# Causal multi-head attention, then a gated feed-forward block, with layer normalisations

A Trainium2 kernel in raw Bass for eight cores, and a series of changes to it. Each change is traced through the code, then its result is given.

Each core handles half of one sequence's query blocks: eight passes of two heads each run 68 score steps. PE fills `sps`, Scalar applies `Exp` into a rotating `pt` buffer, Vector multiplies in the masks, and PE accumulates the values into `ops`. A generator interleaves the next pass's projections and the norm bound used as softmax bias, and finished units are normalised through a reciprocal that travels through DRAM. The output projection, residual and first layer normalisation follow per 128-token tile, with `ybf` holding the normalised tile until `turn` transposes it into `x1T`. The gated feed-forward and second normalisation then run in four groups. Order comes from hand-counted semaphores, one each for PE, Vector and Scalar and separate ones for the DMA streams; many buffers share SBUF bytes with buffers of an earlier phase.

## The inputs

The reference program's inputs, by name, type and shape, before any split over the cores:

~~~text
L0_attn_x: float32 [4, 4096, 1024]
L0_attn_Wq: float32 [1024, 1024]
L0_attn_Wk: float32 [1024, 1024]
L0_attn_Wv: float32 [1024, 1024]
L0_attn_Wo: float32 [1024, 1024]
L0_ffn_w_gate: int32 [3072, 1024]
L0_ffn_w_up: int32 [3072, 1024]
L0_ffn_w_down: int32 [1024, 3072]
~~~

## The kernel

This version passes the check below.

~~~python
import numpy as np
import ml_dtypes
from contextlib import ExitStack
import concourse.bass as bass
import concourse.mybir as mybir
from concourse.bass_utils import run_bass_kernel_spmd
F32 = mybir.dt.float32
BF16 = mybir.dt.bfloat16
I32 = mybir.dt.int32
AF = mybir.ActivationFunctionType
AX = mybir.AxisListType
ALU = mybir.AluOpType
SBUF_BASE = 16512
FULL_CFG = dict(D=1024, NH=16, DH=64, HID=3072, T=4096, B=4,
                SCALE=0.125, QSCALE=1.0 / 127.0, EPS=1e-5)
def _own_blocks(cfg, parity):
    return [2 * j + parity for j in range(cfg["T"] // 256)]
def _key_blocks(cfg, parity):
    out = []
    for g in range(cfg["T"] // 1024):
        out += [8 * g + 2 * j + parity for j in range(4)]
        out += [8 * g + 2 * j + 1 - parity for j in range(4)]
    return out
def preload_table_set(nc, set_name):
    from concourse.hw_specs import get_activation_tables
    names = list(get_activation_tables(nc.m.arch))
    idx = names.index(set_name)
    return nc.scalar.add_instruction(mybir.InstLoadActFuncSet(
        name=nc.get_next_instruction_name(), act_func_set_id=idx, ins=[], outs=[]))
class Sem:
    def __init__(self, stack, nc, name):
        self.h = stack.enter_context(nc.semaphore(name))
        self.n = 0
    def inc(self, instr, k=1):
        instr.then_inc(self.h, k)
        self.n += k
        return self.n
def wait(engine, sem, value):
    if value > 0:
        engine.wait_ge(sem.h, value)
def bank_steps(g):
    steps = []
    for kb in range(8 * g):
        steps.append(([(kb, 0, 512, 0)], None))
    own, oth = 8 * g, 8 * g + 4
    for base, m in ((own, 0), (oth, 1)):
        steps.append(([(base, 0, 512, 0)], (m, 1)))
    for base, m in ((own, 0), (oth, 1)):
        steps.append(([(base + 1, 128, 384, 0), (base + 3, 384, 128, 384)], (m, 384)))
    steps.append(([(own + 2, 256, 256, 0), (oth + 2, 256, 256, 256)], (2, 256)))
    return steps
def build_program(cfg):
    D, NH, HID, T = cfg["D"], cfg["NH"], cfg["HID"], cfg["T"]
    NCH = D // 128
    NHC = HID // 128
    TOWN = T // 2
    NTS = T // 512
    NBANK = TOWN // 512
    NPASS = NH // 2
    NTT = TOWN // 128
    NWB = 4
    NPT = 4
    NOS = 3
    QS = cfg["QSCALE"]
    VW = 4 * 65
    EPS = float(cfg["EPS"])
    nc = bass.Bass("TRN2", target_bir_lowering=False, num_devices=1)
    pe, dve, act, pool, sp_q = nc.tensor, nc.vector, nc.scalar, nc.gpsimd, nc.sync
    xP = nc.dram_tensor("xP", [NTS, 128, NCH * 512], F32, kind="ExternalInput").ap()
    xtok = nc.dram_tensor("xtok", [TOWN, D], F32, kind="ExternalInput").ap()
    wqP = nc.dram_tensor("wqP", [NPASS, 128, NCH * 128], F32, kind="ExternalInput").ap()
    wkP = nc.dram_tensor("wkP", [NPASS, 128, NCH * 128], F32, kind="ExternalInput").ap()
    wvP = nc.dram_tensor("wvP", [NPASS // 2, 128, NCH * 256], F32, kind="ExternalInput").ap()
    woP = nc.dram_tensor("woP", [128, NCH * D], F32, kind="ExternalInput").ap()
    wguP = nc.dram_tensor("wguP", [NHC, 128, 2 * D], I32, kind="ExternalInput").ap()
    wdP = nc.dram_tensor("wdP", [128, NHC * D], I32, kind="ExternalInput").ap()
    maskd = nc.dram_tensor("maskd", [128, 3 * 512], BF16, kind="ExternalInput").ap()
    identd = nc.dram_tensor("identd", [128, 128], BF16, kind="ExternalInput").ap()
    selfd = nc.dram_tensor("selfd", [128, 4], F32, kind="ExternalInput").ap()
    yout = nc.dram_tensor("yout", [TOWN, D], F32, kind="ExternalOutput").ap()
    linvd = nc.dram_tensor("linvd", [NPASS * NBANK, 1024], F32, kind="Internal").ap()
    KB = 1024
    st = ExitStack()
    with st:
        def region(offset):
            at = [SBUF_BASE + offset]
            def place(name, shape, dtype):
                size = {F32: 4, BF16: 2}[dtype]
                for n in shape[1:]:
                    size *= n
                t = nc.alloc_sbuf_tensor_at(name, shape, dtype, offset=at[0])
                at[0] += (size + 31) // 32 * 32
                return t
            return place
        A0, B0, C0 = 0, 64 * KB, 112 * KB
        D0 = C0 + 58 * KB
        F0 = D0 + 28 * KB
        at_a = region(A0)
        xb = [at_a(f"xb{i}", [128, NCH * 512], BF16) for i in range(NTS)]
        at_a = region(A0)
        x1 = [at_a(f"x1_{t}", [128, D], F32) for t in range(NTT)]
        at_b = region(B0)
        ofm = at_b("ofm", [128, NCH * TOWN], BF16)
        wkb = [at_b(f"wkb{i}", [128, NCH * 128], BF16) for i in range(2)]
        wqb = [at_b(f"wqb{i}", [128, NCH * 128], BF16) for i in range(2)]
        wvb = [at_b(f"wvb{i}", [128, NCH * 256], BF16) for i in range(2)]
        at_b = region(B0 + 32 * KB)
        wob = at_b("wob", [128, NCH * D], BF16)
        at_b = region(B0)
        wd = at_b("wd", [128, NHC * D], BF16)
        at_c = region(C0)
        kbuf = [at_c(f"kbuf{i}", [128, T], BF16) for i in range(2)]
        qbuf = [at_c(f"qbuf{i}", [128, TOWN], BF16) for i in range(2)]
        vbuf = [at_c(f"vbuf{i}", [128, 32 * VW], BF16) for i in range(2)]
        at_c = region(C0)
        x1T = [at_c(f"x1T{i}", [128, NCH * 512], BF16) for i in range(4)]
        wgu = [at_c(f"wgu{i}", [128, 2 * D], BF16) for i in range(NWB)]
        ybf = [at_c(f"ybf{i}", [128, D], BF16) for i in range(3)]
        sgb = [at_c(f"sgb{i}", [128, 512], BF16) for i in range(2)]
        at_d = region(D0)
        pt = [at_d(f"pt{i}", [128, 1024], BF16) for i in range(NPT)]
        ostg = [at_d(f"ostg{i}", [65, 1024], F32) for i in range(NOS)]
        lb = [at_d(f"lb{i}", [64, 1024], F32) for i in range(2)]
        at_d = region(D0)
        hbuf = at_d("hbuf", [128, NHC * 512], BF16)
        at_f = region(F0)
        sq = at_f("sq", [128, 2048], BF16)
        mk = at_f("mk", [128, 3 * 512], BF16)
        ident = at_f("ident", [128, 128], BF16)
        onesb = at_f("onesb", [128, 32], BF16)
        onesf = at_f("onesf", [128, 128], F32)
        self4 = at_f("self4", [128, 4], F32)
        epsc = at_f("epsc", [128, 1], F32)
        cbias = [at_f(f"cbias{i}", [128, 1], F32) for i in range(2)]
        red = at_f("red", [128, 4], F32)
        e8 = at_f("e8", [128, 8], F32)
        kq = at_f("kq", [128, 4], F32)
        lcol = [at_f(f"lcol{i}", [128, 8], F32) for i in range(4)]
        rcol = [at_f(f"rcol{i}", [128, 8], F32) for i in range(4)]
        st6 = [at_f(f"st6_{i}", [128, 12], F32) for i in range(2)]
        mv = [at_f(f"mv{t}", [128, 8], F32) for t in range(NTT)]
        s_pe = Sem(st, nc, "s_pe")
        s_dve = Sem(st, nc, "s_dve")
        s_act = Sem(st, nc, "s_act")
        s_ini = Sem(st, nc, "s_ini")
        s_xb = [Sem(st, nc, f"s_xb{i}") for i in range(NTS)]
        s_wk = [Sem(st, nc, f"s_wk{i}") for i in range(2)]
        s_wq = [Sem(st, nc, f"s_wq{i}") for i in range(2)]
        s_wv = [Sem(st, nc, f"s_wv{i}") for i in range(2)]
        s_lc = [Sem(st, nc, f"s_lc{i}") for i in range(4)]
        s_lw = [Sem(st, nc, f"s_lw{i}") for i in range(4)]
        s_lb = [Sem(st, nc, f"s_lb{i}") for i in range(2)]
        s_wo = Sem(st, nc, "s_wo")
        s_x1 = [Sem(st, nc, f"s_x1{i}") for i in range(4)]
        s_wg = [Sem(st, nc, f"s_wg{i}") for i in range(NWB)]
        s_wd = [Sem(st, nc, f"s_wd{i}") for i in range(6)]
        s_out = Sem(st, nc, "s_out")
        s_ini.inc(sp_q.dma_start(mk[:, :], maskd), 16)
        s_ini.inc(sp_q.dma_start(ident[:, :], identd), 16)
        s_ini.inc(sp_q.dma_start(self4[:, :], selfd), 16)
        dve.memset(onesb[:, :], 1.0)
        dve.memset(onesf[:, :], 1.0)
        dve.memset(epsc[:, :], EPS)
        for i in range(2):
            ones_at = vbuf[i][:, :].rearrange("p (k c) -> p k c", c=65)[:, :, 64:65]
            s_dve.inc(dve.memset(ones_at, 1.0))
        preset = s_dve.n
        preload_table_set(nc, "natural_log_exp_and_others")
        wk_at, wq_at, wv_at = {}, {}, {}
        def load_wk(p):
            wk_at[p] = s_wk[p % 2].inc(pool.dma_start(wkb[p % 2][:, :], wkP[p]), 16)
        def load_wq(p):
            wq_at[p] = s_wq[p % 2].inc(pool.dma_start(wqb[p % 2][:, :], wqP[p]), 16)
        def load_wv(v):
            wv_at[v] = s_wv[v % 2].inc(pool.dma_start(wvb[v % 2][:, :], wvP[v]), 16)
        def load_x(ts):
            s_xb[ts].inc(pool.dma_start(xb[ts][:, :], xP[ts]), 16)
        load_wk(0)
        load_x(0)
        load_wq(0)
        load_wv(0)
        for ts in range(1, NTS):
            load_x(ts)
        load_wk(1)
        load_wq(1)
        load_wv(1)
        att_ps = ExitStack()
        sps = [att_ps.enter_context(nc.psum_tensor(f"sps{i}", [128, 1024], F32))
               for i in range(2)]
        ops = att_ps.enter_context(nc.psum_tensor("ops", [65, 1024], F32))
        pp = [att_ps.enter_context(nc.psum_tensor(f"pp{i}", [128, 512], F32))
              for i in range(2)]
        pp_free = [0, 0]
        pp_turn = [0]
        def next_pp():
            i = pp_turn[0] % 2
            pp_turn[0] += 1
            return i
        k_ready, q_ready, v_ready, c_ready = {}, {}, {}, {}
        def k_group(p, ts):
            i = next_pp()
            wait(pe, s_dve, pp_free[i])
            wait(pe, s_wk[p % 2], wk_at[p])
            wait(pe, s_xb[ts], 16)
            for c in range(NCH):
                mm = pe.matmul(pp[i][:, :], wkb[p % 2][:, c * 128:(c + 1) * 128],
                               xb[ts][:, c * 512:(c + 1) * 512],
                               start=(c == 0), stop=(c == NCH - 1))
                if c < NCH - 1:
                    yield 1.0
            s_pe.inc(mm)
            wait(dve, s_pe, s_pe.n)
            s_dve.inc(dve.tensor_copy(kbuf[p % 2][:, ts * 512:(ts + 1) * 512], pp[i][:, :]))
            pp_free[i] = s_dve.n
            k_ready[p] = s_dve.n
            yield 1.0
        def q_group(p, g):
            i = next_pp()
            wait(pe, s_dve, pp_free[i])
            wait(pe, s_wq[p % 2], wq_at[p])
            wait(pe, s_xb[2 * g], 16)
            for c in range(NCH):
                mm = pe.matmul(pp[i][:, :], wqb[p % 2][:, c * 128:(c + 1) * 128],
                               xb[2 * g][:, c * 512:(c + 1) * 512],
                               start=(c == 0), stop=(c == NCH - 1))
                if c < NCH - 1:
                    yield 1.0
            s_pe.inc(mm)
            wait(dve, s_pe, s_pe.n)
            s_dve.inc(dve.tensor_scalar_mul(qbuf[p % 2][:, g * 512:(g + 1) * 512],
                                            pp[i][:, :], cfg["SCALE"]))
            pp_free[i] = s_dve.n
            q_ready[p] = s_dve.n
            yield 1.0
        def v_group(v, ts, half):
            i = next_pp()
            wait(pe, s_dve, pp_free[i])
            wait(pe, s_wv[v % 2], wv_at[v])
            wait(pe, s_xb[ts], 16)
            for b in range(2):
                t0 = (2 * half + b) * 128
                for c in range(NCH):
                    mm = pe.matmul(pp[i][:, b * 256:(b + 1) * 256],
                                   xb[ts][:, c * 512 + t0:c * 512 + t0 + 128],
                                   wvb[v % 2][:, c * 256:(c + 1) * 256],
                                   start=(c == 0), stop=(c == NCH - 1))
                    if b == 0 or c < NCH - 1:
                        yield 0.52
            s_pe.inc(mm)
            wait(dve, s_pe, s_pe.n)
            kb = ts * 4 + half * 2
            dst = vbuf[v % 2][:, kb * VW:(kb + 2) * VW].rearrange(
                "p (k c) -> p k c", c=65)[:, :, 0:64]
            src = pp[i][:, :].rearrange("p (k c) -> p k c", c=64)
            s_dve.inc(dve.tensor_copy(dst, src))
            pp_free[i] = s_dve.n
            v_ready[v] = s_dve.n
            yield 0.52
        sq_free = [0]
        sq_at = [0, 0]
        nrm_at = [0, 0, 0]
        act_c = [0]
        e8_free = [0]
        def squares(p, part):
            src = (kbuf[p % 2][:, 0:2048], kbuf[p % 2][:, 2048:4096], qbuf[p % 2][:, :])[part]
            wait(dve, s_dve, max(k_ready[p], q_ready.get(p, 0)))
            wait(dve, s_pe, sq_free[0])
            for h in range(2):
                s_dve.inc(dve.tensor_mul(sq[:, h * 1024:(h + 1) * 1024],
                                         src[:, h * 1024:(h + 1) * 1024],
                                         src[:, h * 1024:(h + 1) * 1024]))
            sq_at[0] = s_dve.n
        def norms(p, part):
            i = next_pp()
            wait(pe, s_dve, max(pp_free[i], sq_at[0], preset))
            for j in range(4):
                mm = pe.matmul(pp[i][32 * j:32 * j + 32, :], onesb[:, :],
                               sq[:, j * 512:(j + 1) * 512], start=True, stop=True)
            s_pe.inc(mm)
            sq_free[0] = s_pe.n
            wait(dve, s_pe, s_pe.n)
            s_dve.inc(dve.reduce_max(red[:, part:part + 1], pp[i][:, :], axis=AX.X))
            pp_free[i] = s_dve.n
            nrm_at[part] = s_dve.n
        def spread(p):
            wait(dve, s_ini, s_ini.n)
            wait(dve, s_dve, s_dve.n)
            wait(dve, s_pe, e8_free[0])
            s_dve.inc(dve.tensor_max(red[:, 0:1], red[:, 0:1], red[:, 1:2]))
            wait(dve, s_dve, s_dve.n)
            dve.tensor_scalar_mul(e8[:, 0:4], self4[:, :], red[:, 0:1])
            s_dve.inc(dve.tensor_scalar_mul(e8[:, 4:8], self4[:, :], red[:, 2:3]))
            sq_at[1] = s_dve.n
        def gather_max(p):
            i = next_pp()
            wait(pe, s_dve, max(pp_free[i], sq_at[1]))
            e8_free[0] = s_pe.inc(pe.matmul(pp[i][:, 0:8], onesf[:, :], e8[:, :],
                                            start=True, stop=True))
            wait(dve, s_pe, s_pe.n)
            wait(dve, s_act, act_c[0])
            s_dve.inc(dve.reduce_max(kq[:, 0:2], pp[i][:, 0:8].rearrange(
                "p (a b) -> p a b", a=2), axis=AX.X))
            pp_free[i] = s_dve.n
            sq_at[1] = s_dve.n
        def roots(p):
            wait(act, s_dve, sq_at[1])
            s_act.inc(act.activation(kq[:, 2:4], kq[:, 0:2], AF.Ln))
            wait(act, s_act, s_act.n)
            act_c[0] = s_act.inc(act.activation(kq[:, 0:2], kq[:, 2:4], AF.Exp, scale=0.5))
            wait(dve, s_act, s_act.n)
            c_ready[p] = s_dve.inc(dve.scalar_tensor_tensor(
                cbias[p % 2][:, 0:1], kq[:, 0:1], -1.0, kq[:, 1:2],
                op0=ALU.mult, op1=ALU.mult))
        def bound(p):
            squares(p, 0)
            yield 0.5
            norms(p, 0)
            squares(p, 1)
            yield 1.5
            norms(p, 1)
            squares(p, 2)
            yield 1.5
            norms(p, 2)
            spread(p)
            yield 1.5
            gather_max(p)
            yield 0.5
            roots(p)
            yield 0.0
        def together(groups, stages):
            for g in groups:
                yield from g
                cost = next(stages, None)
                if cost is not None:
                    yield cost
            for cost in stages:
                yield cost
        def proj_kq(p):
            for ts in range(NTS):
                yield from k_group(p, ts)
                if ts % 2 == 1:
                    yield from q_group(p, ts // 2)
            if p + 2 < NPASS:
                wait(pool, s_pe, s_pe.n)
                load_wk(p + 2)
                load_wq(p + 2)
        def filler(p):
            if p + 1 >= NPASS:
                return
            v = (p + 2) // 2
            yield from proj_kq(p + 1)
            groups = []
            if 2 * v < NPASS:
                lo = 0 if p % 2 == 0 else NTS // 2
                groups = [v_group(v, ts, h) for ts in range(lo, lo + NTS // 2) for h in range(2)]
            yield from together(groups, bound(p + 1))
            if p % 2 == 1 and v + 1 < NPASS // 2:
                wait(pool, s_pe, s_pe.n)
                load_wv(v + 1)
        def filler_cost(p):
            if p + 1 >= NPASS:
                return 0.0
            cost = 12 * 8 + 5.5
            if 2 * ((p + 2) // 2) < NPASS:
                cost += 8 * 16 * 0.52
            return cost
        for ts in range(NTS):
            for _ in k_group(0, ts):
                pass
            if ts % 2 == 0:
                for _ in q_group(0, ts // 2):
                    pass
            if ts < NTS - 1:
                for h in range(2):
                    for _ in v_group(0, ts, h):
                        pass
            if ts == NTS // 2:
                squares(0, 0)
            if ts == NTS // 2 + 1:
                norms(0, 0)
        wait(pool, s_pe, s_pe.n)
        load_wk(2)
        load_wq(2)
        squares(0, 1)
        for _ in v_group(0, NTS - 1, 0):
            pass
        norms(0, 1)
        squares(0, 2)
        for _ in v_group(0, NTS - 1, 1):
            pass
        norms(0, 2)
        spread(0)
        gather_max(0)
        roots(0)
        plan = []
        for p in range(NPASS):
            for g in range(NBANK):
                bs = bank_steps(g)
                for n, (segs, mask) in enumerate(bs):
                    plan.append(dict(p=p, g=g, unit=p * NBANK + g, segs=segs, mask=mask,
                                     first=(n == 0), last=(n == len(bs) - 1),
                                     opens=(g == 0 and n == 0)))
        exp_at = {}
        pt_at = {}
        pv_at = {}
        evac_at = [0]
        pending = []
        wo_ready = {}
        def scores(j):
            s = plan[j]
            p, g = s["p"], s["g"]
            buf = sps[j % 2]
            kt, qt = kbuf[p % 2], qbuf[p % 2]
            if j >= 2:
                wait(pe, s_act, exp_at[j - 2])
            if s["opens"]:
                wait(pe, s_dve, max(k_ready[p], q_ready[p]))
            for kb, q0, w, so in s["segs"]:
                for h in range(2):
                    r = slice(64 * h, 64 * h + 64)
                    mm = pe.matmul(buf[:, h * 512 + so:h * 512 + so + w],
                                   kt[r, kb * 128:kb * 128 + 128],
                                   qt[r, g * 512 + q0:g * 512 + q0 + w],
                                   start=True, stop=True)
            s_pe.inc(mm)
            wait(act, s_pe, s_pe.n)
            if s["opens"]:
                wait(act, s_dve, c_ready[p])
            exp_at[j] = s_act.inc(act.activation(pt[j % NPT][:, :], buf[:, :], AF.Exp,
                                                 bias=cbias[p % 2][:, 0:1]))
            pt_at[j] = (s_act, s_act.n)
        def masks(j):
            s = plan[j]
            if s["mask"] is None:
                return
            kind, stride = s["mask"]
            wait(dve, s_act, exp_at[j])
            if j == 0:
                wait(dve, s_ini, s_ini.n)
            t = pt[j % NPT][:, :]
            m = mk[:, kind * 512:(kind + 1) * 512]
            if stride == 1:
                tv = t.rearrange("p (h q) -> p h q", h=2)[:, :, 0:128]
                mv_ = m[:, 0:256].rearrange("p (h q) -> p h q", h=2)
                s_dve.inc(dve.tensor_mul(tv, tv, mv_))
            else:
                for h in range(2):
                    n = 512 // 128
                    tv = t[:, h * 512:(h + 1) * 512].rearrange(
                        "p (b q) -> p b q", b=n)[:, 0:n:stride // 128, :]
                    mv_ = m[:, h * 256:(h + 1) * 256].rearrange("p (b q) -> p b q", b=2)
                    s_dve.inc(dve.tensor_mul(tv, tv, mv_))
            pt_at[j] = (s_dve, s_dve.n)
        def values(j, phase):
            s = plan[j]
            p = s["p"]
            vt = vbuf[(p // 2) % 2]
            if phase == 0:
                wait(pe, pt_at[j][0], pt_at[j][1])
                if s["first"]:
                    wait(pe, s_dve, evac_at[0])
                if s["opens"]:
                    wait(pe, s_dve, v_ready[p // 2])
            else:
                wait(pe, s_pe, pv_at[j])
            flip = (phase + j) % 2
            for kb, q0, w, so in s["segs"]:
                for half in range(2):
                    h = half ^ flip
                    r = slice(64 * half, 64 * half + 64)
                    c0 = kb * VW + (2 * (p % 2) + h) * 65
                    mm = pe.matmul(ops[:, h * 512 + q0:h * 512 + q0 + w],
                                   vt[r, c0:c0 + 65],
                                   pt[j % NPT][r, h * 512 + so:h * 512 + so + w],
                                   start=(s["first"] and phase == 0),
                                   stop=(s["last"] and phase == 1),
                                   skip_group_check=True)
            pv_at[j] = s_pe.inc(mm)
        ostg_free = [0] * NOS
        lb_free = [0, 0]
        def unit_out(u, j):
            o = ostg[u % NOS]
            wait(dve, s_pe, pv_at[j])
            wait(dve, s_dve, ostg_free[u % NOS])
            evac_at[0] = s_dve.inc(dve.tensor_copy(o[:, :], ops[:, :]))
            i = u % 4
            wait(sp_q, s_dve, s_dve.n)
            s_lc[i].inc(sp_q.dma_start(lcol[i][:, :], o[64:65, :]), 16)
        def unit_recip(u):
            i = u % 4
            wait(dve, s_lc[i], s_lc[i].n)
            wait(dve, s_lw[i], s_lw[i].n)
            s_dve.inc(dve.reciprocal(rcol[i][:, :], lcol[i][:, :]))
            wait(sp_q, s_dve, s_dve.n)
            s_lw[i].inc(sp_q.dma_start(
                linvd[u:u + 1, :].rearrange("o (p f) -> (o p) f", f=8), rcol[i][:, :]), 16)
            wait(sp_q, s_lw[i], s_lw[i].n)
            k = u % 2
            wait(sp_q, s_dve, lb_free[k])
            s_lb[k].inc(sp_q.dma_start(
                lb[k][:, :], linvd[u:u + 1, :].partition_broadcast(64)), 16)
        def unit_scale(u):
            k = u % 2
            p, g = u // NBANK, u % NBANK
            o = ostg[u % NOS]
            wait(dve, s_lb[k], s_lb[k].n)
            for h in range(2):
                s_dve.inc(dve.tensor_mul(
                    ofm[64 * h:64 * h + 64, p * TOWN + g * 512:p * TOWN + g * 512 + 512],
                    o[0:64, h * 512:(h + 1) * 512], lb[k][:, h * 512:(h + 1) * 512]))
            ostg_free[u % NOS] = s_dve.n
            lb_free[k] = s_dve.n
            wo_ready[u] = s_dve.n
        def settle(now):
            while pending and pending[0][0] <= now:
                pending.pop(0)[1]()
        def x1_load(t):
            s_x1[t // 4].inc(pool.dma_start(x1[t][:, :], xtok[t * 128:(t + 1) * 128, :]), 16)
        work = filler(0)
        credit = [0.0]
        rate = [filler_cost(0) / 66.0]
        def fill(least):
            if credit[0] < least:
                return
            while credit[0] > 0:
                cost = next(work, None)
                if cost is None:
                    credit[0] = 0.0
                    return
                credit[0] -= cost
        scores(0)
        scores(1)
        NJ = len(plan)
        for j in range(NJ + 1):
            if j > 0:
                values(j - 1, 0)
            if j + 2 < NJ:
                s = plan[j + 2]
                if s["opens"]:
                    for _ in work:
                        pass
                    p = s["p"]
                    work = filler(p)
                    rate[0] = filler_cost(p) / 66.0
                    credit[0] = 0.0
                    if p == NPASS - 1:
                        wait(pool, s_pe, s_pe.n)
                        s_wo.inc(pool.dma_start(wob[:, :], woP), 16)
                scores(j + 2)
            if j < NJ:
                masks(j)
            if j > 0:
                values(j - 1, 1)
                done = plan[j - 1]
                if done["last"]:
                    u = done["unit"]
                    unit_out(u, j - 1)
                    pending.append((j + 4, lambda u=u: unit_recip(u)))
                    pending.append((j + 12, lambda u=u: unit_scale(u)))
                    pending.sort(key=lambda e: e[0])
                if done["p"] == NPASS - 1 and (j - 1) % 4 == 0:
                    t = (j - 1 - (NJ - 68)) // 4
                    if 0 <= t < NTT:
                        wait(pool, s_pe, s_pe.n)
                        x1_load(t)
            settle(j)
            credit[0] += rate[0]
            fill(2.0 if (j > 0 and plan[j - 1]["last"]) else 4.0)
        att_pe = s_pe.n
        att_act = s_act.n
        att_dve = s_dve.n
        att_ps.close()
        dps = [[st.enter_context(nc.psum_tensor(f"dps{i}_{h}", [128, 512], F32))
                for h in range(2)] for i in range(2)]
        ups = [st.enter_context(nc.psum_tensor(f"ups{i}", [128, 512], F32)) for i in range(2)]
        gps = st.enter_context(nc.psum_tensor("gps", [128, 512], F32))
        tps = st.enter_context(nc.psum_tensor("tps", [128, 1024], BF16))
        dps_free = [[(s_act, att_act)] * 2, [(s_act, att_act)] * 2]
        tps_free = [(s_dve, att_dve)]
        ybf_free = [att_pe] * 3
        ybf_at = {}
        x1T_at = {}
        def moments(t, h, ready):
            xv = x1[t][:, h * 512:(h + 1) * 512]
            wait(dve, s_dve, ready)
            s_dve.inc(dve.bn_stats(st6[t % 2][:, 6 * h:6 * h + 6], xv))
        def mean_var(t):
            m = mv[t]
            wait(dve, s_dve, s_dve.n)
            s_dve.inc(dve.bn_aggr(m[:, 0:2], st6[t % 2][:, :]))
            wait(dve, s_dve, s_dve.n)
            return s_dve.inc(dve.tensor_scalar_mul(m[:, 4:5], m[:, 0:1], -1.0))
        def rstd_shift(t, ready):
            m = mv[t]
            wait(act, s_dve, ready)
            s_act.inc(act.activation(m[:, 5:6], m[:, 1:2], AF.Ln, bias=epsc[:, 0:1]))
            wait(act, s_act, s_act.n)
            s_act.inc(act.activation(m[:, 2:3], m[:, 5:6], AF.Exp, scale=-0.5))
            wait(act, s_act, s_act.n)
            s_act.inc(act.activation(m[:, 3:4], m[:, 4:5], AF.Identity, scale=m[:, 2:3]))
            wait(act, s_act, s_act.n)
        def out_proj(t):
            g, i = t // 4, t % 2
            if t % 4 == 0:
                wait(pe, s_dve, max(wo_ready[p * NBANK + g] for p in range(NPASS)))
                if t == 0:
                    wait(pe, s_wo, s_wo.n)
            for h in range(2):
                wait(pe, dps_free[i][h][0], dps_free[i][h][1])
                for kc in range(NCH):
                    mm = pe.matmul(dps[i][h][:, :],
                                   ofm[:, kc * TOWN + t * 128:kc * TOWN + t * 128 + 128],
                                   wob[:, kc * D + h * 512:kc * D + h * 512 + 512],
                                   start=(kc == 0), stop=(kc == NCH - 1))
                s_pe.inc(mm)
                wait(dve, s_pe, s_pe.n)
                if h == 0:
                    wait(dve, s_x1[t // 4], s_x1[t // 4].n)
                xv = x1[t][:, h * 512:(h + 1) * 512]
                s_dve.inc(dve.tensor_add(xv, dps[i][h][:, :], xv))
                dps_free[i][h] = (s_dve, s_dve.n)
                moments(t, h, s_dve.n)
            ready = mean_var(t)
            rstd_shift(t, ready)
            wait(act, s_pe, ybf_free[t % 3])
            ybf_at[t] = s_act.inc(act.activation(ybf[t % 3][:, :], x1[t][:, :], AF.Identity,
                                                 bias=mv[t][:, 3:4], scale=mv[t][:, 2:3]))
        def turn(t):
            g, k = t // 4, t % 4
            wait(pe, s_act, ybf_at[t])
            wait(pe, tps_free[0][0], tps_free[0][1])
            for c in range(NCH):
                mm = pe.transpose(tps[:, c * 128:(c + 1) * 128],
                                  ybf[t % 3][:, c * 128:(c + 1) * 128], ident[:, :])
            ybf_free[t % 3] = s_pe.inc(mm)
            wait(act, s_pe, s_pe.n)
            dst = x1T[g][:, :].rearrange("p (c q) -> p c q", c=NCH)[:, :, k * 128:(k + 1) * 128]
            src = tps[:, :].rearrange("p (c q) -> p c q", c=NCH)
            x1T_at[g] = s_act.inc(act.copy(dst, src))
            tps_free[0] = (s_act, s_act.n)
        wgu_free = [att_pe] * NWB
        wgu_at = {}
        wgu_next = [0]
        def load_wgu():
            n = wgu_next[0]
            if n >= NBANK * NHC:
                return
            i = n % NWB
            wait(pool, s_pe, wgu_free[i])
            wgu_at[n] = s_wg[i].inc(pool.dma_start(wgu[i][:, :], wguP[n % NHC]), 16)
            wgu_next[0] += 1
        wd_next = [0]
        def load_wd():
            n = wd_next[0]
            if n < 6:
                s_wd[n].inc(pool.dma_start(wd[:, n * 4 * D:(n + 1) * 4 * D],
                                           wdP[:, n * 4 * D:(n + 1) * 4 * D]), 16)
                wd_next[0] += 1
        for _ in range(NWB):
            load_wgu()
        LAG = 2
        for t in range(NTT + LAG):
            if t == 2:
                settle(NJ + 100)
                ofm_done = s_dve.n
            if t < NTT:
                out_proj(t)
            if t == NTT - 1:
                wait(pool, s_pe, s_pe.n)
            if t >= LAG:
                turn(t - LAG)
        gps_free = [0]
        ups_free = [0, 0]
        sgb_free = [0, 0]
        h_at = {}
        h_free = [0]
        def gate_up(g):
            xt = x1T[g]
            wait(pe, s_act, x1T_at[g])
            for hc in range(NHC):
                n = g * NHC + hc
                i = n % NWB
                j = hc % 2
                wait(pe, s_wg[i], wgu_at[n])
                wait(pe, s_act, gps_free[0])
                if n == 0:
                    wait(pe, s_dve, max(pp_free))
                for c in range(NCH):
                    mm = pe.matmul(gps[:, :], wgu[i][:, c * 128:(c + 1) * 128],
                                   xt[:, c * 512:(c + 1) * 512],
                                   start=(c == 0), stop=(c == NCH - 1))
                g_done = s_pe.inc(mm)
                wait(pe, s_dve, ups_free[j])
                for c in range(NCH):
                    mm = pe.matmul(ups[j][:, :], wgu[i][:, D + c * 128:D + (c + 1) * 128],
                                   xt[:, c * 512:(c + 1) * 512],
                                   start=(c == 0), stop=(c == NCH - 1))
                wgu_free[i] = s_pe.inc(mm)
                wait(act, s_pe, g_done)
                wait(act, s_dve, sgb_free[j])
                gps_free[0] = s_act.inc(act.activation(sgb[j][:, :], gps[:, :], AF.Silu, scale=QS))
                wait(dve, s_pe, max(wgu_free[i], h_free[0]))
                wait(dve, s_act, s_act.n)
                h_at[hc] = s_dve.inc(dve.scalar_tensor_tensor(
                    hbuf[:, hc * 512:(hc + 1) * 512], ups[j][:, :], QS * QS, sgb[j][:, :],
                    op0=ALU.mult, op1=ALU.mult))
                ups_free[j] = s_dve.n
                sgb_free[j] = s_dve.n
                load_wgu()
                if hc % 2 == 0:
                    load_wd()
        ln2_ready = {}
        def finish_tile(t):
            rstd_shift(t, ln2_ready[t])
            s_act.inc(act.activation(x1[t][:, :], x1[t][:, :], AF.Identity,
                                     bias=mv[t][:, 3:4], scale=mv[t][:, 2:3]))
            wait(sp_q, s_act, s_act.n)
            s_out.inc(sp_q.dma_start(yout[t * 128:(t + 1) * 128, :], x1[t][:, :]), 16)
        def down(g):
            preload_table_set(nc, "natural_log_exp_and_others")
            for k in range(4):
                t = 4 * g + k
                i = t % 2
                for h in range(2):
                    wait(pe, dps_free[i][h][0], dps_free[i][h][1])
                    for hc in range(NHC):
                        if k == 0 and h == 0:
                            wait(pe, s_dve, h_at[hc])
                            if g == 0 and hc % 4 == 0:
                                wait(pe, s_wd[hc // 4], 16)
                        mm = pe.matmul(dps[i][h][:, :],
                                       hbuf[:, hc * 512 + k * 128:hc * 512 + k * 128 + 128],
                                       wd[:, hc * D + h * 512:hc * D + h * 512 + 512],
                                       start=(hc == 0), stop=(hc == NHC - 1))
                    s_pe.inc(mm)
                    wait(dve, s_pe, s_pe.n)
                    xv = x1[t][:, h * 512:(h + 1) * 512]
                    wait(dve, s_act, ybf_at[t])
                    s_dve.inc(dve.scalar_tensor_tensor(xv, xv, mv[t][:, 2:3], dps[i][h][:, :],
                                                       op0=ALU.mult, op1=ALU.add))
                    dps_free[i][h] = (s_dve, s_dve.n)
                    moments(t, h, s_dve.n)
                ln2_ready[t] = mean_var(t)
                if g > 0:
                    finish_tile(t - 4)
                if g == NBANK - 1:
                    finish_tile(t)
            h_free[0] = s_pe.n
        for g in range(NBANK):
            preload_table_set(nc, "silu_and_others")
            gate_up(g)
            down(g)
        wait(sp_q, s_out, s_out.n)
    return nc
def make_core_inputs(cfg, x, wq, wk, wv, wo, wg, wu, wd):
    bf = ml_dtypes.bfloat16
    tril = np.triu(np.ones((128, 128), np.float32))
    D, HID, T = cfg["D"], cfg["HID"], cfg["T"]
    nch, nhc, npass = D // 128, HID // 128, cfg["NH"] // 2
    def rows_by_chunk(w, cols):
        n = w.shape[0] // cols
        return np.ascontiguousarray(
            w.T.reshape(nch, 128, n, cols).transpose(2, 1, 0, 3)).reshape(n, 128, nch * cols)
    wqP = rows_by_chunk(wq, 128)
    wkP = rows_by_chunk(wk, 128)
    wvP = rows_by_chunk(wv, 256)
    woP = np.ascontiguousarray(
        wo.T.reshape(nch, 128, D).transpose(1, 0, 2)).reshape(128, nch * D)
    wguP = np.ascontiguousarray(np.concatenate(
        [rows_by_chunk(wg, 128), rows_by_chunk(wu, 128)], axis=2))
    wdP = np.ascontiguousarray(
        wd.T.reshape(nhc, 128, D).transpose(1, 0, 2)).reshape(128, nhc * D)
    identv = np.eye(128, dtype=np.float32).astype(bf)
    selfv = np.zeros((128, 4), np.float32)
    for s in range(4):
        selfv[32 * s, s] = 1.0
    in_maps = []
    for c in range(2 * cfg["B"]):
        b, H = c // 2, c % 2
        cols = np.concatenate([np.arange(g * 128, (g + 1) * 128) for g in _own_blocks(cfg, H)])
        keys = np.concatenate([np.arange(g * 128, (g + 1) * 128) for g in _key_blocks(cfg, H)])
        xk = x[b][keys]
        xP = np.ascontiguousarray(
            xk.reshape(T // 512, 512, nch, 128).transpose(0, 3, 2, 1)).reshape(
                T // 512, 128, nch * 512)
        other = np.full((128, 128), float(H), np.float32)
        maskv = np.concatenate([tril] * 4 + [other] * 4 + [tril, other] * 2, axis=1).astype(bf)
        in_maps.append(dict(
            xP=xP, xtok=np.ascontiguousarray(x[b][cols]), wqP=wqP, wkP=wkP, wvP=wvP,
            woP=woP, wguP=wguP, wdP=wdP, maskd=maskv, identd=identv, selfd=selfv))
    return in_maps
def assemble_output(cfg, results):
    T, D, B = cfg["T"], cfg["D"], cfg["B"]
    out = np.empty((B, T, D), np.float32)
    for c, r in enumerate(results):
        b, H = c // 2, c % 2
        cols = np.concatenate([np.arange(g * 128, (g + 1) * 128) for g in _own_blocks(cfg, H)])
        out[b, cols, :] = np.asarray(r["yout"])
    return out
def kernel(L0_attn_x, L0_attn_Wq, L0_attn_Wk, L0_attn_Wv, L0_attn_Wo,
           L0_ffn_w_gate, L0_ffn_w_up, L0_ffn_w_down):
    cfg = FULL_CFG
    x = np.ascontiguousarray(np.asarray(L0_attn_x, dtype=np.float32))
    in_maps = make_core_inputs(
        cfg, x,
        np.asarray(L0_attn_Wq, np.float32), np.asarray(L0_attn_Wk, np.float32),
        np.asarray(L0_attn_Wv, np.float32), np.asarray(L0_attn_Wo, np.float32),
        np.asarray(L0_ffn_w_gate, np.int32), np.asarray(L0_ffn_w_up, np.int32),
        np.asarray(L0_ffn_w_down, np.int32))
    nc = build_program(cfg)
    res = run_bass_kernel_spmd(nc, in_maps, core_ids=list(range(2 * cfg["B"])))
    return assemble_output(cfg, res.results)
~~~

## The check

Each version is built for the chip and then run in the instruction-level simulator with its race detector on. The run must end, and the outputs must be finite and agree with the reference within bounds. A version can fail by a data race (a PSUM bank conflict among them), a semaphore race, a deadlock, NaN or inf, wrong values, a read of memory that it has not written, or a refusal by the build. The simulator fills memory that was never written with NaN and refuses most reads of bytes that still belong to an earlier tile.

## Change 1, to the kernel above

~~~diff
--- before.py
+++ after.py
@@ -115,7 +115,7 @@
         at_c = region(C0)
         x1T = [at_c(f"x1T{i}", [128, NCH * 512], BF16) for i in range(4)]
         wgu = [at_c(f"wgu{i}", [128, 2 * D], BF16) for i in range(NWB)]
-        ybf = [at_c(f"ybf{i}", [128, D], BF16) for i in range(3)]
+        ybf = [at_c(f"ybf{i}", [128, D], BF16) for i in range(2)]
         sgb = [at_c(f"sgb{i}", [128, 512], BF16) for i in range(2)]
         at_d = region(D0)
         pt = [at_d(f"pt{i}", [128, 1024], BF16) for i in range(NPT)]
@@ -577,7 +577,7 @@
         tps = st.enter_context(nc.psum_tensor("tps", [128, 1024], BF16))
         dps_free = [[(s_act, att_act)] * 2, [(s_act, att_act)] * 2]
         tps_free = [(s_dve, att_dve)]
-        ybf_free = [att_pe] * 3
+        ybf_free = [att_pe, att_pe]
         ybf_at = {}
         x1T_at = {}
         def moments(t, h, ready):
@@ -622,8 +622,8 @@
                 moments(t, h, s_dve.n)
             ready = mean_var(t)
             rstd_shift(t, ready)
-            wait(act, s_pe, ybf_free[t % 3])
-            ybf_at[t] = s_act.inc(act.activation(ybf[t % 3][:, :], x1[t][:, :], AF.Identity,
+            wait(act, s_pe, ybf_free[t % 2])
+            ybf_at[t] = s_act.inc(act.activation(ybf[t % 2][:, :], x1[t][:, :], AF.Identity,
                                                  bias=mv[t][:, 3:4], scale=mv[t][:, 2:3]))
         def turn(t):
             g, k = t // 4, t % 4
@@ -631,8 +631,8 @@
             wait(pe, tps_free[0][0], tps_free[0][1])
             for c in range(NCH):
                 mm = pe.transpose(tps[:, c * 128:(c + 1) * 128],
-                                  ybf[t % 3][:, c * 128:(c + 1) * 128], ident[:, :])
-            ybf_free[t % 3] = s_pe.inc(mm)
+                                  ybf[t % 2][:, c * 128:(c + 1) * 128], ident[:, :])
+            ybf_free[t % 2] = s_pe.inc(mm)
             wait(act, s_pe, s_pe.n)
             dst = x1T[g][:, :].rearrange("p (c q) -> p c q", c=NCH)[:, :, k * 128:(k + 1) * 128]
             src = tps[:, :].rearrange("p (c q) -> p c q", c=NCH)
~~~

The change cuts ybf from three buffers to two, indexes ybf and ybf_free by t % 2, and so places sgb lower in its region. Two things are to be checked: whether the activation of out_proj(t) writes ybf[t % 2] only after the transposes of turn(t - 2) have read it, and whether sgb at its new offset covers only bytes no longer in use.

In trip 2 the loop calls `out_proj(2)` and then, with `LAG = 2`, `turn(0)`; both use `ybf[0]`. When `out_proj(2)` emits `wait(act, s_pe, ybf_free[t % 2])`, `ybf_free[0]` still holds `att_pe`, because `turn(0)` has not yet stored its count. The Scalar engine learns of later PE work only through `rstd_shift(t, ready)`, whose `s_dve` count follows the second-half matmuls of `out_proj(2)`. The eight transposes of `turn(0)` stand behind those matmuls on PE. They wait for `ybf_at[0]`, the write of tile 0, and nothing holds the write of tile 2 behind them. Tile 2 can land in `ybf[0]` before or while `turn(0)` reads it.

`x1T` takes 32 KiB, `wgu` 16 KiB and `ybf` now 4 KiB, so `sgb` covers 52 to 54 KiB past `C0`, bytes of `vbuf[1]` during attention. Its first write follows `wait(act, s_pe, g_done)`, a count above `att_pe`, when the last `values` reads are over. That place holds; `ybf[0]` carries the data race.

Verdict: it fails with a data race.

Result: the version failed with a data race.

~~~text
RaceCondition: Single-core race (core 0)
WRITE(ybf0_90) without proper synchronization with prior op READ(ybf0_90) which is PE instruction #5785, but this WRITE is only synchronized with PE instructions through #5784.
Prior Instruction I-10881 :  PE Matmult out=[dt.bfloat16@tps_set:[[1024, 128], [1, 128]]] in=[dt.bfloat16@ident_106_set:[[128, 128], [1, 128]], dt.bfloat16@ybf0_90_set:[[1024, 128], [1, 128]]] start_tensor_calc=True stop_tensor_calc=True is_transpose=True tile_size=(128, 128) tile_position=(0, 0) 
Current Instruction I-10878 : ACT Activation out=[dt.bfloat16@ybf0_90_set:[[1024, 128], [1, 1024]]] in=[dt.float32@x1_2_53_set:[[1024, 128], [1, 1024]], dt.float32@mv2_128_set+3:[[8, 128], [1, 1]], dt.float32@mv2_128_set+2:[[8, 128], [1, 1]], 0] func=ActivationFunctionType.Identity  update:S[s_act]++1
~~~

## Change 2, to the kernel above

~~~diff
--- before.py
+++ after.py
@@ -663,12 +663,12 @@
             if t == 2:
                 settle(NJ + 100)
                 ofm_done = s_dve.n
+            if t >= LAG:
+                turn(t - LAG)
             if t < NTT:
                 out_proj(t)
             if t == NTT - 1:
                 wait(pool, s_pe, s_pe.n)
-            if t >= LAG:
-                turn(t - LAG)
         gps_free = [0]
         ups_free = [0, 0]
         sgb_free = [0, 0]
@@ -712,6 +712,20 @@
         ln2_ready = {}
         def finish_tile(t):
             rstd_shift(t, ln2_ready[t])
+            if t == NTT - 1:
+                both = s_act.n
+                s_act.inc(act.activation(x1[t][:, 0:512], x1[t][:, 0:512], AF.Identity,
+                                         bias=mv[t][:, 3:4], scale=mv[t][:, 2:3]))
+                wait(sp_q, s_act, s_act.n)
+                s_out.inc(sp_q.dma_start(yout[t * 128:(t + 1) * 128, 0:512],
+                                         x1[t][:, 0:512]), 16)
+                wait(dve, s_act, both)
+                s_dve.inc(dve.tensor_scalar(x1[t][:, 512:D], x1[t][:, 512:D], mv[t][:, 2:3],
+                                            mv[t][:, 3:4], ALU.mult, ALU.add))
+                wait(sp_q, s_dve, s_dve.n)
+                s_out.inc(sp_q.dma_start(yout[t * 128:(t + 1) * 128, 512:D],
+                                         x1[t][:, 512:D]), 16)
+                return
             s_act.inc(act.activation(x1[t][:, :], x1[t][:, :], AF.Identity,
                                      bias=mv[t][:, 3:4], scale=mv[t][:, 2:3]))
             wait(sp_q, s_act, s_act.n)
~~~

The change issues turn(t - LAG) before out_proj(t) and splits the last tile's final normalisation and store between the Scalar and Vector engines. Two things are to be checked: whether ybf, ybf_free and tps_free still order each write and read under the new sequence, and whether the tensor_scalar on x1[t][:, 512:D] follows the writes of mv[t] and precedes its store.

Trip t emits `turn(t - 2)`, then `out_proj(t)`. The write of `ybf[t % 3]` follows `wait(act, s_pe, ybf_free[t % 3])`. Its last reader, `turn(t - 3)`, was emitted in trip t - 1, so the entry already holds that count; for tiles 0 to 2 it is `att_pe`, past the reads of `vbuf[1]` in those bytes. `turn(t - 2)` awaits `ybf_at[t - 2]`, set two trips earlier, and `tps_free`: first `att_dve`, after the copies out of `pp`, then each `act.copy`. Every wait points backwards, so no circle forms.

`NTT` is 16. In `finish_tile(15)`, `both` is taken after `rstd_shift`, so `wait(dve, s_act, both)` follows the writes of both scalar columns of `mv[15]`. The Trainium skill's page "VectorE: DVE Perf Modes" states that the drain after a Vector instruction does not make a same-engine read after write safe; `moments` has awaited the `s_dve` count of the write to columns 512 to 1023. There Scalar touches only columns 0 to 511 of `x1[15]`. `wait(sp_q, s_dve, s_dve.n)` precedes the second store, and `s_out` ends at 15 × 16 + 32 = 272, which the final wait reads.

Verdict: it passes the check.

Result: the version passed the check.

## Change 3, to the kernel above

~~~diff
--- before.py
+++ after.py
@@ -59,7 +59,7 @@
     NPASS = NH // 2
     NTT = TOWN // 128
     NWB = 4
-    NPT = 4
+    NPT = 6
     NOS = 3
     QS = cfg["QSCALE"]
     VW = 4 * 65
~~~

The change raises NPT from 4 to 6, adding two pt buffers in the region at D0 and moving ostg and lb up. Two things are to be checked: whether each activation into pt[j % NPT] follows the last values matmuls that read that buffer, and whether no byte placed from D0, lb[1] included, is live while a byte placed from F0, such as sq, needs it.

`scores(j)` is emitted in trip j - 2 and fills `pt[j % 6]`, last used by step j - 6, whose `values(j - 6, 1)` was emitted in trip j - 5. Its `wait(act, s_pe, s_pe.n)` awaits a count above `pv_at[j - 6]`. Matmuls complete in program order (the Trainium skill, "PSUM — Partial Sum Buffer"), so those reads are over.

Six `pt` take 12 KiB, `ostg` 12 and `lb` 8: 32 KiB against `F0 = D0 + 28 * KB`. `lb[1]` covers exactly the 4 KiB of `sq`, on partitions 0 to 63. Odd units use it in trips 68p + 22 to 68p + 30 and 68p + 72 to 68p + 80. `filler(p)` spends 96 + 8.32 at 168.06 / 66 per trip before `squares`, so not before trip 68p + 38 (68p + 60 in pass 6, which has no V groups). It is drained by trip 68p + 66.

`squares` awaits the last K or Q copy, an `s_dve` count above that of `unit_scale` at 68p + 30. Before the next fill, `wait(sp_q, s_dve, s_dve.n)` in `unit_recip` covers the `reduce_max` of `norms`, which awaited PE's reads of `sq`. The shared bytes never serve both at once.

Verdict: it passes the check.

Result: the version passed the check.

## Change 4, to the kernel above

~~~diff
--- before.py
+++ after.py
@@ -577,7 +577,7 @@
         tps = st.enter_context(nc.psum_tensor("tps", [128, 1024], BF16))
         dps_free = [[(s_act, att_act)] * 2, [(s_act, att_act)] * 2]
         tps_free = [(s_dve, att_dve)]
-        ybf_free = [att_pe] * 3
+        ybf_free = [att_pe, att_pe]
         ybf_at = {}
         x1T_at = {}
         def moments(t, h, ready):
@@ -622,8 +622,8 @@
                 moments(t, h, s_dve.n)
             ready = mean_var(t)
             rstd_shift(t, ready)
-            wait(act, s_pe, ybf_free[t % 3])
-            ybf_at[t] = s_act.inc(act.activation(ybf[t % 3][:, :], x1[t][:, :], AF.Identity,
+            wait(act, s_pe, ybf_free[t % 2])
+            ybf_at[t] = s_act.inc(act.activation(ybf[t % 2][:, :], x1[t][:, :], AF.Identity,
                                                  bias=mv[t][:, 3:4], scale=mv[t][:, 2:3]))
         def turn(t):
             g, k = t // 4, t % 4
@@ -631,8 +631,8 @@
             wait(pe, tps_free[0][0], tps_free[0][1])
             for c in range(NCH):
                 mm = pe.transpose(tps[:, c * 128:(c + 1) * 128],
-                                  ybf[t % 3][:, c * 128:(c + 1) * 128], ident[:, :])
-            ybf_free[t % 3] = s_pe.inc(mm)
+                                  ybf[t % 2][:, c * 128:(c + 1) * 128], ident[:, :])
+            ybf_free[t % 2] = s_pe.inc(mm)
             wait(act, s_pe, s_pe.n)
             dst = x1T[g][:, :].rearrange("p (c q) -> p c q", c=NCH)[:, :, k * 128:(k + 1) * 128]
             src = tps[:, :].rearrange("p (c q) -> p c q", c=NCH)
~~~

The change indexes ybf and ybf_free by t % 2 with a two-entry ybf_free, while still allocating three ybf buffers. Two things are to be checked: whether out_proj(t) overwrites ybf[t % 2] only after turn(t - 2) has transposed its contents, and whether the unchanged three-buffer allocation keeps sgb at its offset with no instruction depending on ybf[2].

`ybf_free` starts as two entries of `att_pe`, and only `turn` replaces them. Tile 0 goes to `ybf[0]` in trip 0 and tile 1 to `ybf[1]` in trip 1. Trip 2 calls `out_proj(2)` ahead of `turn(0)`, so `wait(act, s_pe, ybf_free[t % 2])` asks only for the end of attention. The chain through `rstd_shift` and `s_dve` reaches as far as the last matmul of `out_proj(2)`. The eight transposes that read `ybf[0]` for tile 0 come after it on PE, and Scalar awaits none of them before it writes tile 2. In `turn(0)`, `wait(pe, s_act, ybf_at[t])` asks for the tile 0 write and stays satisfied once tile 2 has overwritten it. The write and the reads of `ybf[0]` are unordered.

Three `ybf` of 2 KiB still follow 32 KiB of `x1T` and 16 KiB of `wgu`, so `sgb` begins 54 KiB past `C0`. The index `t % 2` reaches only 0 and 1, and no instruction touches `ybf[2]`. This place holds, but the idle buffer separates nothing: tile 2 races with the transposes of tile 0.

Verdict: it fails with a data race.

Result: the version failed with a data race.

~~~text
RaceCondition: Single-core race (core 0)
WRITE(ybf0_90) without proper synchronization with prior op READ(ybf0_90) which is PE instruction #5785, but this WRITE is only synchronized with PE instructions through #5784.
Prior Instruction I-10882 :  PE Matmult out=[dt.bfloat16@tps_set:[[1024, 128], [1, 128]]] in=[dt.bfloat16@ident_107_set:[[128, 128], [1, 128]], dt.bfloat16@ybf0_90_set:[[1024, 128], [1, 128]]] start_tensor_calc=True stop_tensor_calc=True is_transpose=True tile_size=(128, 128) tile_position=(0, 0) 
Current Instruction I-10879 : ACT Activation out=[dt.bfloat16@ybf0_90_set:[[1024, 128], [1, 1024]]] in=[dt.float32@x1_2_53_set:[[1024, 128], [1, 1024]], dt.float32@mv2_129_set+3:[[8, 128], [1, 1]], dt.float32@mv2_129_set+2:[[8, 128], [1, 1]], 0] func=ActivationFunctionType.Identity  update:S[s_act]++1
~~~
